# A change to a kernel

A Trainium2 kernel in raw Bass. Each change is traced through the code before it is run; then its result is given, and at the end why.

## The inputs

From the reference program:

~~~python
kernel_name = 'mk_xattn_ffn_d1_seqx_r4_30f332'
~~~

The reference program's inputs, by name, type and shape:

~~~text
x: float32 [8, 100, 256]
ctx_1024: float32 [8, 361, 256]
L0_xattn_Wq: float32 [256, 256]
L0_xattn_bq: float32 [256]
L0_xattn_Wk: float32 [256, 256]
L0_xattn_bk: float32 [256]
L0_xattn_Wv: float32 [256, 256]
L0_xattn_bv: float32 [256]
L0_xattn_Wo: float32 [256, 256]
L0_xattn_bo: float32 [256]
L0_ffn_router_w: float32 [256, 8]
L0_ffn_expert_bias: float32 [8]
L0_ffn_w1: float32 [8, 256, 256]
L0_ffn_w2: float32 [8, 256, 256]
L0_ffn_w3: float32 [8, 256, 256]
L0_ffn_sw1: float32 [256, 256]
L0_ffn_sw2: float32 [256, 256]
L0_ffn_sw3: float32 [256, 256]
~~~

## The kernel

This version passes the check below. Parts that the changes do not touch are left out, as marked.

~~~python
from contextlib import ExitStack
from typing import Any, NamedTuple
import numpy as np
import concourse.bass as bass
from concourse import mybir
F32 = mybir.dt.float32
F32R = mybir.dt.float32r
BF16 = mybir.dt.bfloat16
I32 = mybir.dt.int32
U32 = mybir.dt.uint32
ACT = mybir.ActivationFunctionType
ALU = mybir.AluOpType
AX_X = mybir.AxisListType.X
P = 128
BANK = 512
EPS = 1e-5
PARTS = 3
RUNS = [(0, 3), (1, 3), (2, 1)]
PASSES = [(0, 0), (1, 0), (0, 1)]
class Step(NamedTuple):
    pair: Any
    odd: int
    @property
    def n(self):
        return 2 * self.pair + self.odd
    def plus(self, k):
        return Step(self.pair + (self.odd + k) // 2, (self.odd + k) % 2)
def at(n):
    return Step(n // 2, n % 2)
def row(ap, n):
    return ap[bass.ds(n, 1)].rearrange("a r c -> (a r) c")
def wait_count(eng, sem, count):
    if isinstance(count, int) and count <= 0:
        return
    eng.wait_ge(sem, count)
def xattn_ffn(nc, x, ctx_in, wq, bq, wk, bk, wv, bv, wo, bo, router_w, expert_bias,
              w1, w2, w3, sw1, sw2, sw3, out):
    B, SQ, D = x.shape
    SK = ctx_in.shape[1]
    H = 16
    HD = D // H
    E, _, F = w1.shape
    KC = D // P
    FC = F // P
    TC = (SK + P - 1) // P
    SKP = TC * P
    LAST = SK - (TC - 1) * P
    SKE = SK + SK % 2
    HG = 4
    G = H // HG
    GQ = HG * SQ
    STACK = sum(k for _, k in RUNS) * HD
    ROWS = STACK + PARTS
    ONES = STACK // 32 * 32
    NT = B * SQ
    HALF = NT // 2
    HB = B // 2
    HM = H // KC
    SCALE = HD ** -0.5
    NW = 3
    S_BANKS = TC
    with ExitStack() as ctx:
        def sb(name, shape, dt=F32):
            return ctx.enter_context(nc.sbuf_tensor(name, shape, dt))
        def sem(name):
            return ctx.enter_context(nc.semaphore(name))
        ident = sb("ident", [P, P])
        identb = sb("identb", [P, P], BF16)
        half_neg = sb("half_neg", [P, B])
# ... lines 70 to 72 left out
        wkv_sb = sb("wkv_sb", [P, 2, KC, D])
        f32r_a = sb("f32r_a", [P, 2 * (2 * KC * D + KC * SKP)], F32R)
        def cut_a(offset, *dims):
            size = 1
            for n in dims:
                size *= n
            v = f32r_a[:, offset:offset + size]
            names = "abc"[:len(dims)]
            return v.rearrange(f"p ({' '.join(names)}) -> p {' '.join(names)}", **dict(zip(names, dims)))
# ... lines 82 to 98 left out
        qr = sb("qr", [P, KC, NT])
        qp = sb("qp", [P, PARTS, KC, NT], BF16)
        qst_all = sb("qst_all", [STACK, H, NT], BF16)
        cx = [sb(f"cx{i}", [P, TC, D]) for i in range(2)]
        ct_part = [cut_a(4 * KC * D + i * KC * SKP, KC, SKP) for i in range(2)]
        kf = sb("kf", [P, KC, SK])
        kr = sb("kr", [P, KC, SK])
        kp = sb("kp", [P, KC, PARTS, SK], BF16)
        kst = [sb(f"kst{i}", [ROWS, H, SKP], BF16) for i in range(2)]
        qst = [sb(f"qst{i}", [ROWS, H, SQ], BF16) for i in range(2)]
        vaug = [sb(f"vaug{i}", [P, TC, H, 2 * HD]) for i in range(2)]
        negm = sb("negm", [SQ, H])
        negm_r = sb("negm_r", [SQ, H])
        mp = [sb(f"mp{i}", [SQ, PARTS, HM], BF16) for i in range(2)]
        mts = [sb(f"mts{i}", [PARTS * HM, SQ], BF16) for i in range(2)]
        probs = [sb(f"probs{i}", [P, TC, GQ]) for i in range(2)]
        den = sb("den", [P, G * SQ])
        ctxn = sb("ctxn", [P, G * SQ])
# ... lines 117 to 123 left out
        biased = sb("biased", [SQ, B, E])
        top8 = sb("top8", [SQ, B, 8])
        top8_i = sb("top8_i", [SQ, B, 8], U32)
        top8_f = sb("top8_f", [SQ, B, 8])
        is_first = sb("is_first", [SQ, B, E])
        is_second = sb("is_second", [SQ, B, E])
        chosen = sb("chosen", [SQ, B, E])
        gate = sb("gate", [SQ, B, 1 + E])
        w_raw = [t[:, :, :].rearrange("p c t -> p (c t)")[:, 0:NW * KC * F].rearrange(
            "p (w c n) -> p w c n", w=NW, c=KC) for t in (xnT, qr)]
        w_part = [[sb(f"w_part{i}_{j}", [P, NW, KC, F], F32R) for j in range(2)] for i in range(2)]
        sil, hm = (qf[:, :, :].rearrange("p c t -> p (c t)")[:, i * FC * HALF:(i + 1) * FC * HALF].rearrange(
            "p (m t) -> p m t", m=FC) for i in range(2))
        h_part = [[cut_a((2 * i + j) * FC * HALF, FC, HALF) for j in range(2)] for i in range(2)]
        q_dram = nc.dram_tensor("q_parts", [PARTS, D, NT], BF16, kind="Internal").ap()
        k_dram = [nc.dram_tensor(f"k_parts{i}", [KC, HM, HD, PARTS, SK], BF16, kind="Internal").ap() for i in range(2)]
        bank = [ctx.enter_context(nc.psum_tensor(f"bank{i}", [P, BANK], F32)) for i in range(8)]
        s_bank = bank[0:3]
        o_bank = bank[3]
        m_bank = bank[4:6]
        mt_bank = [bank[3][0:PARTS * HM, G * SQ:G * SQ + SQ // 2].bitcast(BF16),
                   bank[4][0:PARTS * HM, 0:SQ // 2].bitcast(BF16)]
        g_bank = bank[6:8]
        up_bank = [bank[0:2], bank[2:4]]
        y_bank = [bank[4:6], bank[6:8]]
        s_ones = sem("ident_base")
        s_ident = sem("ident_ready")
        s_const = sem("consts_ready")
        s_kones = sem("k_stack_ones")
        s_step = sem("shift_chain")
        s_nrm = sem("norm_chain")
        s_apart = sem("wait_apart")
        s_iota = sem("iota_ready")
        d_x = sem("x_in")
        d_wkv = [sem("wk_in"), sem("wv_in")]
        d_wq = sem("wq_in")
        d_bias = sem("bias_in")
        d_late = sem("late_consts_in")
        s_wkv_hi = sem("wkv_hi_ready")
        s_wkv_lo = sem("wkv_lo_ready")
        s_vec = sem("vector_chain")
        s_gp = sem("pool_chain")
        s_var = sem("var_ready")
# ... lines 167 to 170 left out
        s_q_mm = sem("q_projected")
        s_qf = sem("qf_ready")
        s_qp = sem("q_parts_ready")
        d_q = [sem(f"q_parts_stored{i}") for i in range(2)]
        d_qst = [sem(f"q_stack_in{i}") for i in range(2)]
        d_cx = [sem(f"ctx_in{i}") for i in range(2)]
        s_ct_mm = sem("ctx_transposed")
        s_ct_hi = sem("ctxT_hi_ready")
        s_ct_lo = sem("ctxT_lo_ready")
        s_k_mm = sem("k_projected")
        s_k_ev = sem("k_evacuated")
        s_v_mm = sem("v_projected")
        s_v_ev = sem("v_evacuated")
        s_kp = sem("k_parts_ready")
        d_k = [sem(f"k_parts_stored_m{m}") for m in range(KC)]
# ... lines 186 to 189 left out
        s_m_mm = sem("max_scores_done")
        s_m_rd = sem("max_reduced")
        s_mp = sem("shift_parts_ready")
        s_mt_mm = sem("shift_transposed")
        s_mt_ev = sem("shift_evacuated")
        d_shift = [[sem(f"shift{i}_in_m{m}") for m in range(KC)] for i in range(2)]
        s_s_mm = sem("scores_done")
# ... lines 197 to 199 left out
        s_o_mm = sem("attn_out_done")
        s_o_ev = sem("attn_out_added")
        s_xn2 = sem("xn2_ready")
        s_x2_mm = sem("xn2_transposed")
# ... lines 204 to 223 left out
        PV0 = 2
        O0 = 2
        ACC0 = B
        block = ctx.enter_context(nc.Block())
        def half_batches(half):
            return range(half * HB, half * HB + HB)
        @block.sync
        def _(sp):
            def load_ctx(b):
                wait_count(sp, s_ct_mm, KC * (b.n - 1))
                sp.dma_start(cx[b.odd][:, 0:TC - 1, :], row(ctx_in, b.n)[0:(TC - 1) * P, :].rearrange(
                    "(c p) d -> p c d", p=P)).then_inc(d_cx[b.odd], 16)
                sp.dma_start(cx[b.odd][0:LAST, TC - 1, :], row(ctx_in, b.n)[(TC - 1) * P:SK, :]).then_inc(d_cx[b.odd], 16)
            def stack_k(b):
                for m in range(KC):
                    sp.wait_ge(s_kp, KC * b.n + m + 1)
                    sp.dma_start(k_dram[b.odd][m].rearrange("h d k t -> (h d) k t"), kp[:, m, :, :]).then_inc(d_k[m], 16)
                for m in range(KC):
                    sp.wait_ge(d_k[m], 16 * (b.n + 1))
                    sp.sem_inc(s_apart, 1)
                    if not (isinstance(b.pair, int) and b.n < 2):
                        sp.wait_ge(s_s_mm, TC * (G * (b.n - 2) + G // KC * (m + 1)))
                        sp.sem_inc(s_apart, 1)
                    first = 0
                    for _, parts in RUNS:
                        sp.dma_start(kst[b.odd][first:first + parts * HD, m * HM:(m + 1) * HM, 0:SK],
                                     k_dram[b.odd][m][:, :, 0:parts, :].rearrange("h d k t -> (d k) h t")
                                     ).then_inc(d_kst[b.odd][m], 16)
# ... lines 252 to 265 left out
            def load_expert(s, first, second, third):
                wait_count(sp, s_w_lo, s.n - 1)
                for i, w in enumerate((first, second, third)):
                    sp.dma_start(w_raw[s.odd][:, i, :, :], w.rearrange("(c p) n -> p c n", p=P)).then_inc(d_w[s.odd], 16)
# ... lines 270 to 278 left out
            sp.wait_ge(s_const, 6)
            for j in range(HG):
                rows = slice(32 * j + HD, 32 * j + 2 * HD)
                sp.dma_start(wo_pad[rows, :, :],
                             wo.rearrange("(g j d) n -> j d g n", j=HG, d=HD)[j]).then_inc(d_late, 16)
                sp.dma_start(bv_pad[rows, :], bv.rearrange("(g j d) -> j d g", j=HG, d=HD)[j],
                             allow_slow_non_contiguous=True).then_inc(d_late, 16)
            sp.dma_start(bo_row[:, :], bo.rearrange("(a n) -> a n", a=1)).then_inc(d_late, 16)
# ... lines 287 to 296 left out
            def iteration(i, load=True, stack=True):
                if load:
                    load_ctx(i.plus(3))
                if stack:
                    stack_k(i.plus(2))
# ... lines 302 to 318 left out
        def _(gp):
            gp.memset(ident[:, :], 0.0).then_inc(s_ones, 1)
            gp.memset(identb[:, :], 0.0).then_inc(s_ones, 1)
            gp.wait_ge(s_ones, 2)
            for t in (ident, identb):
                gp.affine_select(out=t[:, :], in_=t[:, :], compare_op=ALU.not_equal, fill=1.0, base=0,
                                 pattern=[[-1, P]], channel_multiplier=1).then_inc(s_ident, 1)
            gp.memset(half_neg[:, :], -0.5).then_inc(s_gp, 1)
            pair_of_ones = float(np.array([0x3F803F80], np.uint32).view(np.float32)[0])
            for i in range(2):
                gp.memset(kst[i][:, :, SK:SKP], 0.0).then_inc(s_kones, 1)
            gp.wait_ge(s_kones, 2)
            for i in range(2):
# ... lines 332 to 335 left out
            for i in range(2):
                v = vaug[i][:, TC - 1, :, :].rearrange("p h d -> p (h d)")
                gp.affine_select(out=v, in_=v, compare_op=ALU.is_ge, fill=0.0, base=LAST - 1,
                                 pattern=[[0, 2 * D]], channel_multiplier=-1).then_inc(s_gp, 1)
# ... lines 340 to 343 left out
            def split_k(b):
                for m in range(KC):
                    n = 2 * (KC * b.n + m) + 3
                    gp.wait_ge(s_k_ev, KC * b.n + m + 1)
                    gp.tensor_tensor(kr[:, m, :], kf[:, m, :], kp[:, m, 0, :], ALU.subtract).then_inc(s_gp, 1)
                    gp.wait_ge(s_gp, n + 1)
                    wait_count(gp, d_k[m], 16 * b.n)
                    gp.sem_inc(s_apart, 1)
                    gp.tensor_copy(kp[:, m, 1, :], kr[:, m, :]).then_inc(s_gp, 1)
                    gp.wait_ge(s_gp, n + 2)
                    gp.tensor_tensor(kp[:, m, 2, :], kr[:, m, :], kp[:, m, 1, :], ALU.subtract).then_inc(s_kp, 1)
# ... lines 355 to 359 left out
            def cut_weights(s):
                gp.wait_ge(s_w_hi, s.n + 1)
                wait_count(gp, s_dn, 2 * (s.n - 1))
                gp.tensor_tensor(w_part[s.odd][1][:, :, :, :], w_raw[s.odd][:, :, :, :],
                                 w_part[s.odd][0][:, :, :, :].bitcast(F32), ALU.subtract).then_inc(s_w_lo, 1)
            def cut_hidden(s, cut_next=True):
                for half in range(2):
                    if half == 1 and cut_next:
                        cut_weights(s.plus(1))
                    u = 2 * s.n + half
                    gp.wait_ge(s_h_hi, u + 1)
                    wait_count(gp, s_dn, u - 1)
                    gp.tensor_tensor(h_part[half][1][:, :, :], hm[:, :, :],
                                     h_part[half][0][:, :, :].bitcast(F32), ALU.subtract).then_inc(s_h_lo, 1)
            cut_weights(at(0))
            for n, batches in enumerate(LN2):
                cols = slice(batches[0], batches[-1] + 1)
                gp.wait_ge(s_var, n + 2)
                gp.tensor_tensor(rstd[:, cols], var_eps[:, cols], half_neg[0:SQ, cols], ALU.pow).then_inc(s_rstd, 1)
            cut_hidden(at(0))
            with gp.Fori(0, E // 2 - 1) as pair:
                for odd in range(2):
                    cut_hidden(Step(pair, odd).plus(1))
            cut_hidden(at(E - 1))
            cut_hidden(at(E), cut_next=False)
        @block.scalar
        def _(act):
            act.sem_inc(s_exp, EXP0)
            q_bank = [bank[4:6], bank[0:2]]
            def ctx_hi(b):
                wait_count(act, s_v_mm, 2 * b.n)
                for c in range(KC):
                    act.wait_ge(s_ct_mm, KC * b.n + c + 1)
                    act.activation(ct_part[0][:, c, :], g_bank[c][:, 0:SKP], ACT.Copy).then_inc(s_ct_hi, 1)
            def query(half):
                cols = slice(half * HALF, (half + 1) * HALF)
                for c in range(KC):
                    act.wait_ge(s_xt_mm, KC * half + c + 1)
                    act.activation(xnT[:, c, cols], bank[2 * half + c][:, 0:HALF], ACT.Copy).then_inc(s_xt, 1)
                for m in range(KC):
                    act.wait_ge(s_q_mm, KC * half + m + 1)
                    act.activation(qf[:, m, cols], q_bank[half][m][:, 0:HALF], ACT.Identity, bias=bq_col[:, m:m + 1])
                    act.activation(qp[:, 0, m, cols], q_bank[half][m][:, 0:HALF], ACT.Identity,
                                   bias=bq_col[:, m:m + 1]).then_inc(s_qf, 1)
            def evacuate_k(b, m):
                wait_count(act, s_kp, KC * (b.n - 1) + m + 1)
                wait_count(act, d_k[m], 16 * b.n)
                act.wait_ge(s_k_mm, KC * b.n + m + 1)
                act.activation(kf[:, m, :], g_bank[m][:, 0:SK], ACT.Identity, bias=bk_col[:, m:m + 1])
                act.activation(kp[:, m, 0, :], g_bank[m][:, 0:SK], ACT.Identity,
                               bias=bk_col[:, m:m + 1]).then_inc(s_k_ev, 1)
            def evacuate_v(b):
                wait_count(act, s_pv, G * (b.n - 1) + PV0)
                act.wait_ge(s_v_mm, 2 * b.n + 1)
                act.activation(vaug[b.odd][:, 0:TC - 1, :, HD:2 * HD],
                               g_bank[0][:, 0:(TC - 1) * D].rearrange("p (c h d) -> p c h d", h=H, d=HD),
                               ACT.Copy).then_inc(s_v_ev, 1)
                act.wait_ge(s_v_mm, 2 * b.n + 2)
                act.activation(vaug[b.odd][0:LAST, TC - 1, :, HD:2 * HD],
                               g_bank[1][0:LAST, 0:D].rearrange("p (h d) -> p h d", d=HD),
                               ACT.Copy).then_inc(s_v_ev, 1)
            def stack_q(b):
                wait_count(act, s_s_mm, G * TC * (b.n - 1))
                act.activation(qst[b.odd][0:STACK, :, :],
                               qst_all[:, :, bass.ds(b.n * SQ, SQ)], ACT.Copy).then_inc(s_qst, 1)
            def stack_shift(b, m):
                act.wait_ge(s_mt_mm, KC * b.n + m + 1)
                if not (isinstance(b.pair, int) and b.n == 0):
                    before = b.plus(-1)
                    act.wait_ge(d_shift[before.odd][m], 16 * (before.pair + 1))
                act.activation(mts[m][:, :], mt_bank[m], ACT.Copy).then_inc(s_mt_ev, 1)
                act.wait_ge(s_mt_ev, KC * b.n + m + 1)
                act.dma_start(qst[b.odd][STACK:ROWS, m * HM:(m + 1) * HM, :], mts[m][:, :]).then_inc(d_shift[b.odd][m], 16)
            def exponentials(b, g, stack_next=False):
                act.wait_ge(s_pv, G * b.n + g - 1 + PV0)
                for c in range(TC):
                    act.wait_ge(s_s_mm, TC * (G * b.n + g) + c + 1)
                    act.activation(probs[g % 2][:, c, :], s_bank[c][:, 0:GQ], ACT.Exp, scale=SCALE).then_inc(s_exp, 1)
                    if c == 1 and stack_next:
                        stack_shift(b.plus(1), 0)
            def weights_hi(s):
                act.wait_ge(d_w[s.odd], 16 * NW * (s.pair + 1))
                wait_count(act, s_dn, 2 * (s.n - 1))
                act.activation(w_part[s.odd][0][:, :, :, :], w_raw[s.odd][:, :, :, :], ACT.Copy).then_inc(s_w_hi, 1)
            def xn2_hi(half):
                for c in range(KC):
                    act.wait_ge(s_x2_mm, KC * half + c + 1)
                    act.activation(xT_part[0][:, c, half * HALF:(half + 1) * HALF], m_bank[c][:, 0:HALF],
                                   ACT.Copy).then_inc(s_x2_hi, 1)
            ctx_hi(at(0))
            for i in range(2):
                act.wait_ge(d_wkv[i], 16)
                act.activation(wkv_part[0][:, i, :, :], wkv_sb[:, i, :, :], ACT.Copy).then_inc(s_wkv_hi, 1)
            act.wait_ge(d_bias, 32)
            for m in range(KC):
                evacuate_k(at(0), m)
            query(0)
            act.wait_ge(s_gp, 3)
            evacuate_v(at(0))
            ctx_hi(at(1))
            for m in range(KC):
                evacuate_k(at(1), m)
            query(1)
            act.wait_ge(d_qst[0], 16 * STACK // HD)
            stack_q(at(0))
            stack_q(at(1))
            def iteration(i, project=True, maxima=True):
                if maxima:
                    evacuate_v(i.plus(1))
                stack_shift(i, 1)
                if project:
                    ctx_hi(i.plus(2))
                for g in range(G):
                    exponentials(i, g, stack_next=maxima and g == G - 1)
                    if g == 2 and not maxima:
                        xn2_hi(0)
                    if g == 0 and project:
                        for m in range(KC):
                            evacuate_k(i.plus(2), m)
                if project:
                    stack_q(i.plus(2))
            stack_shift(at(0), 0)
            iteration(at(0))
            act.wait_ge(d_qst[1], 16 * STACK // HD)
            with act.Fori(0, B // 2 - 2) as pair:
                iteration(Step(pair, 0).plus(1))
                iteration(Step(pair, 1).plus(1))
            iteration(at(B - 3))
            weights_hi(at(0))
            act.wait_ge(d_late, 16 * (2 * HG + 3))
            act.activation(rw_part[0][:, :, :], rw_sb[:, :, :], ACT.Copy).then_inc(s_rw_hi, 1)
            iteration(at(B - 2), project=False)
            iteration(at(B - 1), project=False, maxima=False)
            def expert_half(s, half, cut_next=True):
                if half == 1 and cut_next:
                    weights_hi(s.plus(1))
                u = 2 * s.n + half
                wait_count(act, s_hm, FC * u)
                for m in range(FC):
                    act.wait_ge(s_up, FC * u + m + 1)
                    act.activation(sil[:, m, :], up_bank[m][0][:, 0:HALF], ACT.Silu).then_inc(s_sil, 1)
                act.wait_ge(s_hm, FC * (u + 1))
                wait_count(act, s_dn, u - 1)
                act.activation(h_part[half][0][:, :, :], hm[:, :, :], ACT.Copy).then_inc(s_h_hi, 1)
            def expert(s, cut_next=True):
                for half in range(2):
                    expert_half(s, half, cut_next)
            expert_half(at(0), 0)
            xn2_hi(1)
            expert_half(at(0), 1)
            act.wait_ge(s_lg, 1)
            act.activation(ex[:, :, :], logits[:, :, :], ACT.Exp).then_inc(s_ex, 1)
            with act.Fori(0, E // 2 - 1) as pair:
                for odd in range(2):
                    expert(Step(pair, odd).plus(1))
            expert(at(E - 1))
            expert(at(E), cut_next=False)
        @block.tensor
        def _(pe):
            def ctx_transposes(b):
                pe.wait_ge(d_cx[b.odd], 32 * (b.pair + 1))
                for c in range(KC):
                    wait_count(pe, s_v_ev, 2 * b.n - 1 + c)
                    for t in range(TC):
                        mm = pe.transpose(g_bank[c][:, t * P:(t + 1) * P], cx[b.odd][:, t, c * P:(c + 1) * P], ident[:, :])
                    mm.then_inc(s_ct_mm, 1)
            def project_k(b, m):
                if m == 0:
                    pe.wait_ge(s_ct_lo, KC * (b.n + 1))
                n = 0
                for c in range(KC):
                    for wi, ci in PASSES:
                        mm = pe.matmul(g_bank[m][:, 0:SKE], wkv_part[wi][:, 0, c, m * P:(m + 1) * P],
                                       ct_part[ci][:, c, 0:SKE], start=(n == 0), stop=(n == KC * len(PASSES) - 1))
                        n += 1
                mm.then_inc(s_k_mm, 1)
            def project_v(b, frees):
                for t in range(TC):
                    if t == 0:
                        pe.wait_ge(*frees[0])
                    if t == TC - 1:
                        pe.wait_ge(*frees[1])
                    dst = g_bank[0][:, t * D:(t + 1) * D] if t < TC - 1 else g_bank[1][:, 0:D]
                    n = 0
                    for c in range(KC):
                        for ci, wi in PASSES:
                            mm = pe.matmul(dst, ct_part[ci][:, c, t * P:(t + 1) * P], wkv_part[wi][:, 1, c, :],
                                           start=(n == 0), stop=(n == KC * len(PASSES) - 1))
                            n += 1
                    if t >= TC - 2:
                        mm.then_inc(s_v_mm, 1)
            def max_scores(b, h):
                wait_count(pe, s_m_rd, H * b.n + h - 1)
                pe.matmul(m_bank[h % 2][0:SQ, 0:SK], qst[b.odd][0:STACK, h, :], kst[b.odd][0:STACK, h, 0:SK],
                          start=True, stop=True).then_inc(s_m_mm, 1)
            def shift_transpose(b, m):
                pe.wait_ge(s_mp, KC * b.n + m + 1)
                wait_count(pe, s_mt_ev, KC * (b.n - 1) + m + 1)
                pe.sem_inc(s_apart, 1)
                pe.transpose(mt_bank[m], mp[m][:, :, :].rearrange("q s h -> q (s h)"),
                             identb[0:SQ, 0:SQ]).then_inc(s_mt_mm, 1)
            def scores(b, g, c):
                pe.wait_ge(s_exp, TC * (G * b.n + g) + c + 1 - TC + EXP0)
                for j in range(HG):
                    h = HG * g + j
                    mm = pe.matmul(s_bank[c][:, j * SQ:(j + 1) * SQ], kst[b.odd][0:ROWS, h, c * P:(c + 1) * P],
                                   qst[b.odd][0:ROWS, h, :], start=True, stop=True)
                mm.then_inc(s_s_mm, 1)
            def context(b, g):
                for c in range(TC):
                    pe.wait_ge(s_exp, TC * (G * b.n + g) + c + 1 + EXP0)
                    for j in range(HG):
                        mm = pe.matmul(o_bank[32 * j:32 * j + 32, g * SQ:(g + 1) * SQ],
                                       vaug[b.odd][:, c, HG * g + j, :], probs[g % 2][:, c, j * SQ:(j + 1) * SQ],
                                       start=(c == 0), stop=(c == TC - 1))
                mm.then_inc(s_pv, 1)
            def attn_out(b, bank_free, groups=range(G)):
                if groups[0] == 0:
                    pe.wait_ge(s_norm, b.n + 1)
                    pe.wait_ge(*bank_free)
                for g in groups:
                    mm = pe.matmul(g_bank[0][0:SQ, 0:D], ctxn[:, g * SQ:(g + 1) * SQ], wo_pad[:, g, :],
                                   start=(g == 0), stop=(g == G - 1))
                if groups[-1] == G - 1:
                    mm.then_inc(s_o_mm, 1)
            pe.sem_inc(s_pv, PV0)
            pe.wait_ge(s_ident, 2)
            q_bank = [bank[4:6], bank[0:2]]
            def query(half):
                pe.wait_ge(s_xn, HB * (half + 1))
                for c in range(KC):
                    for j, b in enumerate(half_batches(half)):
                        mm = pe.transpose(bank[2 * half + c][:, j * SQ:(j + 1) * SQ], xn[:, b, c * P:(c + 1) * P],
                                          ident[0:SQ, 0:SQ])
                    mm.then_inc(s_xt_mm, 1)
                pe.wait_ge(d_wq, 16)
                pe.wait_ge(s_xt, KC * (half + 1))
                for m in range(KC):
                    for c in range(KC):
                        mm = pe.matmul(q_bank[half][m][:, 0:HALF], wq_sb[:, c, m * P:(m + 1) * P],
                                       xnT[:, c, half * HALF:(half + 1) * HALF], start=(c == 0), stop=(c == KC - 1))
                    mm.then_inc(s_q_mm, 1)
            ctx_transposes(at(0))
            pe.wait_ge(s_wkv_lo, 1)
            for m in range(KC):
                project_k(at(0), m)
            query(0)
            pe.wait_ge(s_wkv_lo, 2)
            project_v(at(0), [(s_k_ev, 1), (s_k_ev, 2)])
            ctx_transposes(at(1))
            for m in range(KC):
                project_k(at(1), m)
            query(1)
            pe.wait_ge(d_late, 16 * (2 * HG + 3))
            for g in range(G):
                mm = pe.matmul(o_bank[0:1, 0:D], bv_pad[:, g:g + 1], wo_pad[:, g, :], start=(g == 0), stop=(g == G - 1))
            mm.then_inc(s_bias_mm, 1)
            pe.wait_ge(s_qf, 2 * KC)
            pe.wait_ge(s_qst, 1)
            for m in range(KC):
                pe.wait_ge(d_kst[0][m], 16 * len(RUNS))
                for h in range(m * HM, (m + 1) * HM):
                    max_scores(at(0), h)
            pe.wait_ge(s_bias, 1)
            shift_transpose(at(0), 0)
            def xn2_transposes(half):
                pe.wait_ge(s_xn2, HB * (half + 1))
                if half == 0:
                    pe.wait_ge(s_m_rd, H * B)
                    pe.wait_ge(s_mt_ev, KC * B)
                for c in range(KC):
                    for j, b in enumerate(half_batches(half)):
                        mm = pe.transpose(m_bank[c][:, j * SQ:(j + 1) * SQ], xn[:, b, c * P:(c + 1) * P], ident[0:SQ, 0:SQ])
                    mm.then_inc(s_x2_mm, 1)
            def iteration(i, project=True, maxima=True, before=True):
                if before:
                    pe.wait_ge(s_mt_ev, KC * i.n + 1)
                    context(i.plus(-1), G - 1)
                if maxima:
                    project_v(i.plus(1), [(s_o_ev, i.n - 1 + O0), (s_k_ev, KC * (i.n + 2))])
                shift_transpose(i, 1)
                if project:
                    ctx_transposes(i.plus(2))
                for g in range(G):
                    if g % (G // KC) == 0:
                        pe.wait_ge(d_shift[i.odd][g // (G // KC)], 16 * (i.pair + 1))
                    if maxima and g % (G // KC) == 0:
                        m = g // (G // KC)
                        pe.wait_ge(d_kst[i.plus(1).odd][m], 16 * len(RUNS) * (i.plus(1).pair + 1))
                        if g == 0:
                            pe.wait_ge(s_qst, i.n + 2)
                            pe.wait_ge(s_mt_ev, KC * (i.n + 1))
                    def maximum(j):
                        if maxima:
                            max_scores(i.plus(1), HG * g + j)
                    scores(i, g, 0)
                    maximum(0)
                    if g == 0:
                        scores(i, g, 1)
                        maximum(1)
                        scores(i, g, 2)
                        if project:
                            project_k(i.plus(2), 0)
                        maximum(2)
                        if project:
                            project_k(i.plus(2), 1)
                        maximum(3)
                        continue
                    if g == 1:
                        if before:
                            pe.wait_ge(s_norm, i.n)
                        pe.wait_ge(s_v_ev, 2 * (i.n + 1))
                    context(i, g - 1)
                    scores(i, g, 1)
                    maximum(1)
                    if g == G - 1 and maxima:
                        shift_transpose(i.plus(1), 0)
                    if g == 2 and before:
                        attn_out(i.plus(-1), (s_k_ev, KC * (i.n + 2) + 1) if project else
                                 (s_v_ev, 2 * B) if maxima else (s_o_ev, B - 2 + O0), range(2))
                    scores(i, g, 2)
                    maximum(2)
                    if g == 2 and before:
                        attn_out(i.plus(-1), None, range(2, G))
                        if not maxima:
                            xn2_transposes(0)
                    maximum(3)
            iteration(at(0), before=False)
            with pe.Fori(0, B // 2 - 2) as pair:
                iteration(Step(pair, 0).plus(1))
                iteration(Step(pair, 1).plus(1))
            iteration(at(B - 3))
            iteration(at(B - 2), project=False)
            iteration(at(B - 1), project=False, maxima=False)
            context(at(B - 1), G - 1)
            def logits(half):
                for b in half_batches(half):
                    n = 0
                    for c in range(KC):
                        for xi, wi in PASSES:
                            mm = pe.matmul(g_bank[1][0:SQ, b * E:(b + 1) * E], xT_part[xi][:, c, b * SQ:(b + 1) * SQ],
                                           rw_part[wi][:, c, :], start=(n == 0), stop=(n == KC * len(PASSES) - 1))
                            n += 1
                mm.then_inc(s_lg_mm, 1)
            def up_chunk(s, half, m):
                u = 2 * s.n + half
                wait_count(pe, s_hm, FC * (u - 1) + m + 1)
                for w in range(2):
                    n = 0
                    for c in range(KC):
                        for wi, xi in PASSES:
                            mm = pe.matmul(up_bank[m][w][:, 0:HALF], w_part[s.odd][wi][:, w, c, m * P:(m + 1) * P],
                                           xT_part[xi][:, c, half * HALF:(half + 1) * HALF],
                                           start=(n == 0), stop=(n == KC * len(PASSES) - 1))
                            n += 1
                mm.then_inc(s_up, 1)
            def up(s, half):
                if half == 0:
                    pe.wait_ge(s_w_lo, s.n + 1)
                for m in range(FC):
                    up_chunk(s, half, m)
            def down(s, half):
# ... lines 722 to 724 left out
                for j in range(HB):
                    n = 0
                    for c in range(FC):
                        for hi, wi in PASSES:
                            mm = pe.matmul(y_bank[half][j // 2][0:SQ, (j % 2) * D:(j % 2 + 1) * D],
                                           h_part[half][hi][:, c, j * SQ:(j + 1) * SQ], w_part[s.odd][wi][:, 2, c, :],
                                           start=(n == 0), stop=(n == FC * len(PASSES) - 1))
                            n += 1
                mm.then_inc(s_dn, 1)
            pe.wait_ge(s_x2_lo, KC)
            pe.wait_ge(s_rw_lo, 1)
            logits(0)
            pe.wait_ge(s_w_lo, 1)
            pe.wait_ge(s_exp, TC * G * B + EXP0)
            up_chunk(at(0), 0, 0)
            attn_out(at(B - 1), (s_o_ev, B - 1 + O0))
            up_chunk(at(0), 0, 1)
            xn2_transposes(1)
# ... lines 743 to 746 left out
            pe.wait_ge(s_lg, 1)
            pe.wait_ge(s_o_ev, B + O0)
            with pe.Fori(0, E // 2) as pair:
                for odd in range(2):
# ... lines 751 to 757 left out
        def _(ve):
            chain = [0]
            def link(ins):
                chain[0] += 1
                ins.then_inc(s_vec, 1)
                ve.wait_ge(s_vec, chain[0])
            ve.sem_inc(s_o_ev, O0)
            for i in range(2):
                ve.memset(cx[i][:, TC - 1, :], 0.0).then_inc(s_const, 1)
            ve.memset(bv_pad[:, :], 0.0).then_inc(s_const, 1)
            for i in range(2):
                ve.memset(vaug[i][:, :, :, :], 1.0).then_inc(s_const, 1)
            ve.memset(wo_pad[:, :, :], 0.0).then_inc(s_const, 1)
            def row_stats(b):
                r = x_all[:, bass.ds(b, 1), :].rearrange("q a d -> q (a d)")
                return ve.bn_stats(stats[:, bass.ds(b, 1), :].rearrange("q a s -> q (a s)"), r)
            def var_and_eps(batches):
                first, last = batches[0], batches[-1]
                for b in batches:
                    ins = row_stats(b)
                link(ins)
                for b in batches:
                    ins = ve.bn_aggr(mv[:, b, :], stats[:, b, :])
                link(ins)
                ve.tensor_scalar(var_eps[:, first:last + 1], mv[:, first:last + 1, 1], EPS, None, ALU.add).then_inc(s_var, 1)
            def normalise_x(ready, round_, batches):
                ve.wait_ge(s_rstd, round_)
                for b in batches:
                    ve.tensor_scalar(xn[:, b, :], x_all[:, b, :], mv[:, b, 0:1], rstd[:, b:b + 1],
                                     ALU.subtract, ALU.mult).then_inc(ready, 1)
            def cut_query(half):
                cols = slice(half * HALF, (half + 1) * HALF)
                ve.wait_ge(s_qf, KC * (half + 1))
                link(ve.tensor_tensor(qr[:, :, cols], qf[:, :, cols], qp[:, 0, :, cols], ALU.subtract))
                link(ve.tensor_copy(qp[:, 1, :, cols], qr[:, :, cols]))
                ve.tensor_tensor(qp[:, 2, :, cols], qr[:, :, cols], qp[:, 1, :, cols], ALU.subtract).then_inc(s_qp, 1)
            def ctx_lo(b):
                for c in range(KC):
                    ve.wait_ge(s_ct_hi, KC * b.n + c + 1)
                    ve.tensor_tensor(ct_part[1][:, c, :], g_bank[c][:, 0:SKP],
                                     ct_part[0][:, c, :].bitcast(F32), ALU.subtract).then_inc(s_ct_lo, 1)
            def reduce_max(b, h):
                ve.wait_ge(s_m_mm, H * b.n + h + 1)
                ve.tensor_reduce(negm[:, h:h + 1], m_bank[h % 2][0:SQ, 0:SK], AX_X, ALU.max,
                                 negate=True).then_inc(s_m_rd, 1)
            def cut_shift(b, m, step):
                n = 3 * (KC * b.n + m)
                heads = slice(m * HM, (m + 1) * HM)
                if step == 0:
                    ve.wait_ge(s_m_rd, H * b.n + (m + 1) * HM)
                    wait_count(ve, s_mt_mm, KC * (b.n - 1) + m + 1)
                    ve.tensor_copy(mp[m][:, 0, :], negm[:, heads]).then_inc(s_step, 1)
                elif step == 1:
                    ve.wait_ge(s_step, n + 1)
                    ve.tensor_tensor(negm_r[:, heads], negm[:, heads], mp[m][:, 0, :], ALU.subtract).then_inc(s_step, 1)
                elif step == 2:
                    ve.wait_ge(s_step, n + 2)
                    ve.tensor_copy(mp[m][:, 1, :], negm_r[:, heads]).then_inc(s_step, 1)
                else:
                    ve.wait_ge(s_step, n + 3)
                    ve.tensor_tensor(mp[m][:, 2, :], negm_r[:, heads], mp[m][:, 1, :], ALU.subtract).then_inc(s_mp, 1)
            def maxima_and_shifts(b, between=None):
                for h in range(H):
                    reduce_max(b, h)
                    if HM <= h < HM + 4:
                        cut_shift(b, 0, h - HM)
                    if h == H - 4 and between:
                        between()
                for step in range(4):
                    cut_shift(b, 1, step)
            def denominators(b, half):
                n = 2 * b.n
                if half == 0:
                    ve.wait_ge(s_pv, G * (b.n + 1) + PV0)
                    ve.sem_inc(s_apart, 1)
                    ve.stream_shuffle(den[:, :], o_bank[:, 0:G * SQ],
                                      [i % HD for i in range(32)]).then_inc(s_nrm, 1)
                    ve.wait_ge(s_nrm, n + 1)
                cols = slice(half * G * SQ // 2, (half + 1) * G * SQ // 2)
                ins = ve.reciprocal(den[:, cols], den[:, cols])
                if half:
                    ins.then_inc(s_nrm, 1)
            def normalise(b):
                ve.wait_ge(s_nrm, 2 * b.n + 2)
                wait_count(ve, s_o_mm, b.n)
                ve.tensor_tensor(ctxn[:, :], o_bank[:, 0:G * SQ], den[:, :], ALU.mult).then_inc(s_norm, 1)
            def add_attn_out(b):
                ve.wait_ge(s_o_mm, b.n + 1)
                row = x_all[:, bass.ds(b.n, 1), :].rearrange("q a d -> q (a d)")
                ve.tensor_tensor(row, g_bank[0][0:SQ, 0:D], row, ALU.add).then_inc(s_o_ev, 1)
            def weights_lo(i):
                ve.wait_ge(s_wkv_hi, i + 1)
                ve.tensor_tensor(wkv_part[1][:, i, :, :], wkv_sb[:, i, :, :], wkv_part[0][:, i, :, :].bitcast(F32),
                                 ALU.subtract).then_inc(s_wkv_lo, 1)
# ... lines 852 to 862 left out
            maxima_and_shifts(at(0))
            def iteration(i, project=True, maxima=True, before=True):
                if before:
                    denominators(i.plus(-1), 0)
                if project:
                    ctx_lo(i.plus(2))
                if before:
                    denominators(i.plus(-1), 1)
                    normalise(i.plus(-1))
                if maxima:
                    maxima_and_shifts(i.plus(1), (lambda: add_attn_out(i.plus(-1))) if before else None)
            iteration(at(0), before=False)
# ... lines 875 to 877 left out
            iteration(at(B - 3))
            iteration(at(B - 2), project=False)
            iteration(at(B - 1), project=False, maxima=False)
            def xn2_lo(half):
                cols = slice(half * HALF, (half + 1) * HALF)
                for c in range(KC):
                    ve.wait_ge(s_x2_hi, KC * half + c + 1)
                    ve.tensor_tensor(xT_part[1][:, c, cols], m_bank[c][:, 0:HALF], xT_part[0][:, c, cols].bitcast(F32),
                                     ALU.subtract).then_inc(s_x2_lo, 1)
            def hidden(s, half):
                u = 2 * s.n + half
                wait_count(ve, s_h_lo, u)
                for m in range(FC):
                    ve.wait_ge(s_sil, FC * u + m + 1)
                    ve.tensor_tensor(hm[:, m, :], up_bank[m][1][:, 0:HALF], sil[:, m, :], ALU.mult).then_inc(s_hm, 1)
            ve.wait_ge(s_o_ev, HB + O0)
            var_and_eps(LN2[0])
            ve.wait_ge(d_late, 16 * (2 * HG + 3))
            ve.wait_ge(s_rw_hi, 1)
            ve.tensor_tensor(rw_part[1][:, :, :], rw_sb[:, :, :], rw_part[0][:, :, :].bitcast(F32),
# ... lines 898 to 903 left out
            xn2_lo(0)
            ve.wait_ge(s_o_ev, B - 1 + O0)
            var_and_eps(LN2[1])
            denominators(at(B - 1), 0)
# ... lines 908 to 910 left out
            add_attn_out(at(B - 1))
            ve.wait_ge(s_o_ev, B + O0)
            ve.sem_inc(s_acc, ACC0)
            var_and_eps(LN2[2])
# ... lines 915 to 918 left out
            def wide(t):
                return t.unsqueeze(2).to_broadcast([SQ, B, E])
            ve.wait_ge(s_lg_mm, 2)
            lg = g_bank[1][0:SQ, 0:B * E].rearrange("q (b e) -> q b e", e=E)
            link(ve.tensor_reduce(rowmax[:, :], lg, AX_X, ALU.max))
            ve.tensor_tensor(logits[:, :, :], lg, wide(rowmax[:, :]), ALU.subtract).then_inc(s_lg, 1)
# ... lines 925 to 942 left out
            def add_expert(s, half):
                ve.wait_ge(s_dn, 2 * s.n + half + 1)
                for j, b in enumerate(half_batches(half)):
                    y = y_bank[half][j // 2][0:SQ, (j % 2) * D:(j % 2 + 1) * D]
                    ve.wait_ge(s_acc, ACC0 + B * (s.n - 1) + b + 1)
                    ve.scalar_tensor_tensor(x_all[:, b, :], y, gate[:, b, bass.ds(s.n, 1)], x_all[:, b, :],
                                            ALU.mult, ALU.add).then_inc(s_acc, 1)
# ... lines 950 to 958 left out
_INS = ['x', 'ctx_1024', 'L0_xattn_Wq', 'L0_xattn_bq', 'L0_xattn_Wk', 'L0_xattn_bk', 'L0_xattn_Wv', 'L0_xattn_bv',
        'L0_xattn_Wo', 'L0_xattn_bo', 'L0_ffn_router_w', 'L0_ffn_expert_bias', 'L0_ffn_w1', 'L0_ffn_w2', 'L0_ffn_w3',
        'L0_ffn_sw1', 'L0_ffn_sw2', 'L0_ffn_sw3']
def kernel(**inputs):
# ... lines 963 to 968 left out
    for name in _INS:
        a = _np.ascontiguousarray(inputs[name])
        arrays[f"in_{name}_dram"] = a
        args.append(nc.dram_tensor(f"in_{name}_dram", a.shape, _mybir.dt.from_np(a.dtype), kind="ExternalInput").ap())
    shape = _np.shape(inputs['x'])
    args.append(nc.dram_tensor("out_0_dram", shape, _mybir.dt.float32, kind="ExternalOutput").ap())
# ... lines 975 to 978 left out
~~~

## The check

Each version is built for the chip and then run in the instruction-level simulator with its race detector on. The run must end, and the outputs must be finite and agree with the reference within bounds. A version can fail by a data race, a semaphore race, a deadlock, NaN or inf, wrong values, a read of memory that it has not written, or a refusal by the build. The simulator fills memory that was never written with NaN and refuses most reads of bytes that still belong to an earlier tile. The race detector takes semaphore waits and drains, with what follows from them, as order. Queue order serves between TensorE's matmuls and transposes, except in the row-tile case below; on another engine it does not order a compute instruction's write after an earlier compute instruction's read, whatever the distance. It also counts as data races, when nothing orders them, two engines on one PSUM bank and 32-partition quadrant, reads included; two matmuls from different row tiles of one tiling mode into one bank and quadrant; and two Pool instructions in which different Q7 cores both read or both write the same 16 partitions, the cores being counted from each operand's start partition. A wait on an engine's compute instruction covers its earlier compute instructions. Most reads of SBUF or PSUM bytes last written under another tensor's name are refused, padding included.

## Change 1, to the kernel above

~~~diff
--- before.py
+++ after.py
@@ -142,7 +142,7 @@
         o_bank = bank[3]
         m_bank = bank[4:6]
         mt_bank = [bank[3][0:PARTS * HM, G * SQ:G * SQ + SQ // 2].bitcast(BF16),
-                   bank[4][0:PARTS * HM, 0:SQ // 2].bitcast(BF16)]
+                   bank[0][0:PARTS * HM, 0:SQ // 2].bitcast(BF16)]
         g_bank = bank[6:8]
         up_bank = [bank[0:2], bank[2:4]]
         y_bank = [bank[4:6], bank[6:8]]
@@ -390,7 +390,7 @@
                 wait_count(act, s_v_mm, 2 * b.n)
                 for c in range(KC):
                     act.wait_ge(s_ct_mm, KC * b.n + c + 1)
-                    act.activation(ct_part[0][:, c, :], g_bank[c][:, 0:SKP], ACT.Copy).then_inc(s_ct_hi, 1)
+                    act.activation(ct_part[0][:, c, :], m_bank[c][:, 0:SKP], ACT.Copy).then_inc(s_ct_hi, 1)
             def query(half):
                 cols = slice(half * HALF, (half + 1) * HALF)
                 for c in range(KC):
@@ -464,11 +464,11 @@
             stack_q(at(0))
             stack_q(at(1))
             def iteration(i, project=True, maxima=True):
-                if maxima:
-                    evacuate_v(i.plus(1))
                 stack_shift(i, 1)
                 if project:
                     ctx_hi(i.plus(2))
+                if maxima:
+                    evacuate_v(i.plus(1))
                 for g in range(G):
                     exponentials(i, g, stack_next=maxima and g == G - 1)
                     if g == 2 and not maxima:
@@ -518,14 +518,15 @@
         def _(pe):
             def ctx_transposes(b):
                 pe.wait_ge(d_cx[b.odd], 32 * (b.pair + 1))
+                wait_count(pe, s_m_rd, H * (b.n - 1))
                 for c in range(KC):
-                    wait_count(pe, s_v_ev, 2 * b.n - 1 + c)
                     for t in range(TC):
-                        mm = pe.transpose(g_bank[c][:, t * P:(t + 1) * P], cx[b.odd][:, t, c * P:(c + 1) * P], ident[:, :])
+                        mm = pe.transpose(m_bank[c][:, t * P:(t + 1) * P], cx[b.odd][:, t, c * P:(c + 1) * P], ident[:, :])
                     mm.then_inc(s_ct_mm, 1)
             def project_k(b, m):
                 if m == 0:
                     pe.wait_ge(s_ct_lo, KC * (b.n + 1))
+                wait_count(pe, s_v_ev, 2 * b.n - 1 + m)
                 n = 0
                 for c in range(KC):
                     for wi, ci in PASSES:
@@ -533,8 +534,8 @@
                                        ct_part[ci][:, c, 0:SKE], start=(n == 0), stop=(n == KC * len(PASSES) - 1))
                         n += 1
                 mm.then_inc(s_k_mm, 1)
-            def project_v(b, frees):
-                for t in range(TC):
+            def project_v(b, frees, chunks=range(TC)):
+                for t in chunks:
                     if t == 0:
                         pe.wait_ge(*frees[0])
                     if t == TC - 1:
@@ -606,6 +607,7 @@
             query(0)
             pe.wait_ge(s_wkv_lo, 2)
             project_v(at(0), [(s_k_ev, 1), (s_k_ev, 2)])
+            pe.wait_ge(s_qf, KC)
             ctx_transposes(at(1))
             for m in range(KC):
                 project_k(at(1), m)
@@ -632,14 +634,19 @@
                         mm = pe.transpose(m_bank[c][:, j * SQ:(j + 1) * SQ], xn[:, b, c * P:(c + 1) * P], ident[0:SQ, 0:SQ])
                     mm.then_inc(s_x2_mm, 1)
             def iteration(i, project=True, maxima=True, before=True):
+                frees = [(s_o_ev, i.n - 1 + O0), (s_k_ev, KC * (i.n + 2))]
+                if maxima:
+                    project_v(i.plus(1), frees, [0])
+                if project:
+                    ctx_transposes(i.plus(2))
                 if before:
                     pe.wait_ge(s_mt_ev, KC * i.n + 1)
                     context(i.plus(-1), G - 1)
                 if maxima:
-                    project_v(i.plus(1), [(s_o_ev, i.n - 1 + O0), (s_k_ev, KC * (i.n + 2))])
+                    project_v(i.plus(1), frees, [1])
                 shift_transpose(i, 1)
-                if project:
-                    ctx_transposes(i.plus(2))
+                if maxima:
+                    project_v(i.plus(1), frees, range(2, TC))
                 for g in range(G):
                     if g % (G // KC) == 0:
                         pe.wait_ge(d_shift[i.odd][g // (G // KC)], 16 * (i.pair + 1))
@@ -648,23 +655,21 @@
                         pe.wait_ge(d_kst[i.plus(1).odd][m], 16 * len(RUNS) * (i.plus(1).pair + 1))
                         if g == 0:
                             pe.wait_ge(s_qst, i.n + 2)
-                            pe.wait_ge(s_mt_ev, KC * (i.n + 1))
                     def maximum(j):
                         if maxima:
                             max_scores(i.plus(1), HG * g + j)
+                    if g == 0:
+                        pe.wait_ge(s_mt_ev, KC * (i.n + 1))
+                        for c in range(TC):
+                            scores(i, g, c)
+                        if project:
+                            for m in range(KC):
+                                project_k(i.plus(2), m)
+                        for j in range(HG):
+                            maximum(j)
+                        continue
                     scores(i, g, 0)
                     maximum(0)
-                    if g == 0:
-                        scores(i, g, 1)
-                        maximum(1)
-                        scores(i, g, 2)
-                        if project:
-                            project_k(i.plus(2), 0)
-                        maximum(2)
-                        if project:
-                            project_k(i.plus(2), 1)
-                        maximum(3)
-                        continue
                     if g == 1:
                         if before:
                             pe.wait_ge(s_norm, i.n)
@@ -794,7 +799,7 @@
             def ctx_lo(b):
                 for c in range(KC):
                     ve.wait_ge(s_ct_hi, KC * b.n + c + 1)
-                    ve.tensor_tensor(ct_part[1][:, c, :], g_bank[c][:, 0:SKP],
+                    ve.tensor_tensor(ct_part[1][:, c, :], m_bank[c][:, 0:SKP],
                                      ct_part[0][:, c, :].bitcast(F32), ALU.subtract).then_inc(s_ct_lo, 1)
             def reduce_max(b, h):
                 ve.wait_ge(s_m_mm, H * b.n + h + 1)
~~~

### Trace

1. Hunks in order.
 - `mt_bank[1]` moves from bank 4 to bank 0, 24 × b rows shape kept.
 - `ctx_hi` reads `m_bank[c]` (banks 4, 5), not `g_bank[c]` (6, 7).
 - ACT `iteration`: `evacuate_v` goes after `stack_shift(i, 1)` and `ctx_hi`.
 - `ctx_transposes` writes `m_bank`, waits `s_m_rd` and drops its `s_v_ev` wait; `project_k` gains `s_v_ev`.
 - `project_v` takes `chunks`.
 - PE setup: `pe.wait_ge(s_qf, KC)` before `ctx_transposes(at(1))`.
 - PE `iteration`: V chunk 0, transposes, context, V chunk 1, shift transpose, V chunk 2; g = 0 is regrouped with the `s_mt_ev` wait first.
 - `ctx_lo` reads `m_bank`.

2. Sizes. The code and the input shapes give TC = 3, D = 256, KC = 2, G = 4, H = 16, SKP = 384. A transpose set takes 384 fp32 columns, inside 512. ACT, VectorE and TensorE may all reach PSUM, and the VectorE subtract has one PSUM input, so the operands stay legal.

3. Setup, banks 4 and 5. `ctx_transposes(at(0))` has an `s_m_rd` count below zero and is the first writer. `query(0)` next writes bank[4:6]. Could `ctx_hi(0)` or `ctx_lo(0)` still be reading? `project_k(at(0), 0)` waits `s_ct_lo` ≥ 2, and each `ctx_lo` waits `s_ct_hi`, so both readers are finished. Then `ctx_transposes(at(1))` overwrites the query result. `H * (1 - 1)` = 0 gives no wait, but `s_qf` ≥ 2 covers both activations of m = 0 and 1, the increment being on the second of each pair. `query(1)` uses banks 0 to 3. `max_scores(at(0), 0)` on bank 4 follows `project_k(at(1), 0)`, which waited `s_ct_lo` ≥ 4.

4. Setup, banks 6 and 7. `project_k(at(1), m)` overwrites V(0). It waits `s_v_ev` ≥ 2·1−1+m, so 1 for bank 6 and 2 for bank 7: exactly the two evacuations. Is there a cycle? ACT runs `query(0)`, `evacuate_v(0)`, `ctx_hi(1)`; PE runs `query(0)`, `project_v(0)`, the `s_qf` wait, then the transposes. Each wait points at work issued earlier on the other side.

5. Steady state, transposes of i+2 over the maxima of i. The wait is `s_m_rd` ≥ H·(i+1). At i = 0 that is 16: all of batch 0 reduced; at i = 5 it is 96, batches 0 to 5. PE issued no maximum of i+1 yet. VectorE reaches that count in `maxima_and_shifts(i)` of its previous iteration; the embedded `add_attn_out(i-2)` needs only PE's iteration i−1. No cycle here.

6. The reverse direction: `max_scores(i+1, 0)` overwrites bank 4 while `ctx_lo(i+2)` may read. In the new g = 0 branch both `project_k(i+2, m)` precede `maximum(j)`, and m = 0 waits `s_ct_lo` ≥ 2·(i+3). That covers both chunks. At i = B−2, `project=False` means there are no transposes either.

7. Bank 0 with `mt_bank[1]`. `shift_transpose(i, 1)` follows `context(i-1, 3)`, which waits `s_exp` through the last chunk of group 3, so ACT has read bank 0. At i = 0 there is no context; bank 0 last held `query(1)`, and `pe.wait_ge(s_qf, 2 * KC)` stands before. Forward: `scores(i, 0, 0)` writes bank 0 after `pe.wait_ge(s_mt_ev, KC * (i.n + 1))`, now outside `if maxima`, so i = B−1 has it as well. The 2-byte transpose clears bits in bank 0, yet every later score matmul uses `start=True`, so no partial sum is lost. The half-precision bytes are replaced before the exponentials read them.

8. Removing the `s_mt_ev` wait from the maxima guard: bank 4 no longer holds a shift, so nothing there needed it. `xn2_transposes(0)` keeps its own `s_m_rd` and `s_mt_ev` waits.

9. V chunk 0 now precedes `context(i-1, 3)`. Does bank 6 still have a K reader? The wait is only `s_o_ev` ≥ i−1+O0. At i = 0 that is 1, trivially met; K(1, 0) was evacuated before ACT's `query(1)`, whose `s_xt` and `s_qf` PE awaited. At i = 1 the value is 2, again trivial, and iteration 0 had no `attn_out`. K(2, 0) is evacuated by ACT after `exponentials(0, 0)` and before `exponentials(0, 1)`; PE's `scores(0, 2, c)` and `context(0, 1)` waited for exponentials of group 1. Such a wait covers ACT's earlier compute instructions, so bank 6 is free. For i = 3, `s_o_ev` ≥ 4 means adds of batches 0 and 1 are done, the latter being the last `attn_out` in bank 6. Chunk 1 shares that bank and starts a group after chunk 0's group closed, so the cleared bits do no harm. Chunk 2 keeps `s_k_ev` ≥ 2(i+2).

10. `ct_part` reuse. Transposes of i+2 run between V chunks of i+1, which still read `ct_part`. `ctx_hi(i+2)` waits `s_v_mm` ≥ 2(i+2), posted by chunks 1 and 2, and `ctx_lo` follows `s_ct_hi`. The parts are not overwritten early.

11. Deadlock on ACT order. ACT: `stack_shift(i, 1)` needs `s_mt_mm` = 2i+2. PE's path to it has `s_o_ev`, `d_cx`, `s_m_rd`, `s_mt_ev` ≥ 2i+1 (from `stack_shift(i, 0)` in ACT's previous iteration), `s_exp` of i−1, and `s_mp` ≥ 2i+2 from VectorE's previous iteration. All are earlier. Then `ctx_hi` needs V chunk 2, which waits only for K of i+1. Then `evacuate_v(i+1)` waits `s_pv` of context i−1, already issued. PE's `project_k(i+2)` after scores needs `ctx_lo` and `s_v_ev` 2i+3 and 2i+4, all before ACT's `exponentials(i, 0)`. ACT's `evacuate_k` follows group 0, fed by the three scores issued before. `load_ctx(i+2)` sits in SP's iteration i−1 and needs `s_ct_mm` ≥ 2(i+1), met earlier. Parts of `stack_k`'s neighbourhood are left out; printed waits reach back only.

12. Bank 3: `context(i-1, 3)` still waits `s_mt_ev` ≥ 2i+1, `denominators` waits `s_pv`, and `context(i, 0)` waits `s_norm` ≥ i. No change touches these. `attn_out(i-1)` writes bank 6 after `s_k_ev` 2(i+2)+1, or `s_v_ev` 2B at i = B−2, or `s_o_ev` at the last; all still hold under the new order.

13. Weighing: no fault was found. The riskiest new access is V chunk 0 into bank 6 at i = 1, closed by PE's `s_exp` waits in `scores(b, g, c)`; next is bank 0, closed by `pe.wait_ge(s_mt_ev, KC * (i.n + 1))`. The forecast is a pass, with the remaining doubt in the left-out lines.

Verdict before the run: it passes the check (chance of passing: 88 in 100).

### Result

The version passed the check.

## Why change 1 passed

A near version deadlocked:

~~~text
DeadlockException: Deadlock detected!
simulate(): machine quiescent with 32 timeline(s) still parked — deadlock:
  core 0 I-105: parked on SemWait { wait: SyncWait { sync_type: semaphore, id: 139, ant_name: Some("k_parts_ready"), wait_mode: sem_ge_imm, wait_value: Some(3), wait_reg: None }, receive_overhead_ns: 0 }
  core 0 I-1354: parked on SemWait { wait: SyncWait { sync_type: semaphore, id: 150, ant_name: Some("max_reduced"), wait_mode: sem_ge_imm, wait_value: Some(16), wait_reg: None }, receive_overhead_ns: 29 }
[cut]
~~~

From that version to this one:

~~~diff
--- before.py
+++ after.py
@@ -519,5 +519,5 @@
             def ctx_transposes(b):
                 pe.wait_ge(d_cx[b.odd], 32 * (b.pair + 1))
-                wait_count(pe, s_m_rd, H * b.n)
+                wait_count(pe, s_m_rd, H * (b.n - 1))
                 for c in range(KC):
                     for t in range(TC):
~~~

The rebuilt order could most easily have broken at the new wait in `ctx_transposes`. The transposes of batch b overwrite banks 4 and 5, so the maxima reduced there must be finished, but only those PE has already issued. `wait_count(pe, s_m_rd, H * (b.n - 1))` asks for exactly that: in iteration i, b = i+2, the count is 16·(i+1), which is batches 0 to i. For `ctx_transposes(at(1))` it is 0, so no wait is emitted, and `pe.wait_ge(s_qf, KC)` protects the query result there.

The near version has `H * b.n`, which is 16 for `at(1)`. The message shows I-1354 parked on `max_reduced` at 16, which is likely this PE wait. PE's own `max_scores(at(0), h)` come later in its queue, so nothing can raise the count. I-105, parked on `k_parts_ready` at 3, fits SP's `stack_k` for batch 1, m = 0 (2·1+0+1): `project_k(at(1), 0)` sits behind the blocked transposes. In the loop the near count would be 16·(i+2), again maxima not yet issued (not run).

Going the other way, `project_k` waits `s_ct_lo` before `maximum(j)`, so the scores cannot overwrite transposes still being read. The deciding rule, a wait must not need work queued behind it, comes from the code and the message.

On a chip. No chip run of this version is shown, and a pass in the simulator leaves that open.

The trace in hindsight. Steps 3 and 5 decided it. Step 3 computed `H * (1 - 1)` = 0 and found `s_qf` ≥ 2 covering the bank reuse. Step 5 recounted `s_m_rd` as 16 at i = 0 and 96 at i = 5 and noted that PE had issued no maximum of i+1. Steps 6, 7, 9 and 10 close the bank and `ct_part` reuse with the right waits, and step 11 closes the engine cycles.

False: step 1, "24 × b rows shape kept". `PARTS * HM` is 3·8 = 24 rows, with no factor b; nothing later rests on it.

Step 11 rested partly on SP code that is left out, as it said. The pass settles that doubt for the simulator.

To carry over. When work on one in-order queue moves to a bank that later work on that queue also uses, compute the new wait's count for the setup call and a middle trip, and check that it covers, together with the other waits there, every earlier user but none queued behind it.
